# Keeping the channel sums of four images in PSUM across all units, with a smaller flush ring, double-buffered weights and a reworked non-zero count

A Trainium2 kernel in raw Bass, reviewed for correctness before it was run.

## The reference

~~~python
import numpy as np
import jax
import jax.numpy as jnp
def _softmax(x, axis=-1):
    return jax.nn.softmax(x, axis=axis)
def _gelu(x):
    return jax.nn.gelu(x, approximate=True)
def _silu(x):
    return jax.nn.silu(x)
def _sigmoid(x):
    return jax.nn.sigmoid(x)
def _layernorm(x, axis=-1, eps=1e-5):
    m = jnp.mean(x, axis=axis, keepdims=True)
    v = jnp.var(x, axis=axis, keepdims=True)
    return (x - m) / jnp.sqrt(v + eps)
def _scatter_add(tgt, idx, src, axis=0):
    return tgt.at[idx].add(src)
def _segment_sum(src, seg, n):
    return jax.ops.segment_sum(src, seg, n)
kernel_name = 'mk_conv_preact_d1_conv_nchw64_3bdc3f'
def setup_inputs(seed: int = 0):
    np.random.seed(seed)
    _w = jnp.asarray
    def _rec_inputs():
        import jax
        import jax.numpy as jnp
        _gk = jax.random.key(seed)
        x = -7.791e-05 + 0.5477 * jax.random.normal(jax.random.fold_in(_gk, 1), (16, 64, 256, 256), jnp.float32)
        return x
    x = _rec_inputs()
    def _L0_conv_setup():
        import jax, jax.numpy as jnp
        import numpy as np
        EPS = 0.001
        key = jax.random.key(seed)
        k1, k2 = jax.random.split(key)
        B, C, W, H = (16, 64, 256, 256)
        x = jax.random.normal(k1, (B, C, W, H), dtype=jnp.float32)
        keep = (jax.random.uniform(k2, (B, W, H)) < 0.3).astype(jnp.float32)
        x = x * keep[:, None, :, :]
        return {'x': x}
    _L0_conv_all = _L0_conv_setup()
    _L0_conv_in = {k: v for k, v in _L0_conv_all.items() if k in ()}
    del _L0_conv_all
    return {
        "x": x,
    }
def reference(x):
    import jax
    import jax.numpy as jnp
    def _L0_conv_ref(x):
        import jax, jax.numpy as jnp
        import numpy as np
        EPS = 0.001
        B, C, W, H = x.shape
        x1 = x.sum(axis=1)
        m = x1 != 0
        mf = m.astype(x.dtype)
        n = mf.sum(axis=(1, 2))
        Nmax = n.max()
        pad = Nmax - n
        total = (B * Nmax).astype(x.dtype)
        x00 = x[:, :, 0, 0]
        sum_c = jnp.einsum('bcwh,bwh->c', x, mf) + jnp.einsum('bc,b->c', x00, pad)
        mean = sum_c / total
        d = x - mean[None, :, None, None]
        var = (jnp.einsum('bcwh,bwh->c', d * d, mf) + jnp.einsum('bc,b->c', (x00 - mean[None, :]) ** 2, pad)) / total
        inv = 1.0 / jnp.sqrt(var + EPS)
        xn = x * inv[None, :, None, None]
        out = jnp.where(m[:, None, :, :], xn, x)
        has_pad = (pad > 0)[:, None]
        out = out.at[:, :, 0, 0].set(jnp.where(has_pad, x00 * inv[None, :], out[:, :, 0, 0]))
        return out
    def _gn(v, G=32, eps=1e-5):
        B_, C_, H_, W_ = v.shape
        g = v.reshape(B_, G, C_ // G, H_, W_)
        m = jnp.mean(g, axis=(2, 3, 4), keepdims=True)
        s = jnp.var(g, axis=(2, 3, 4), keepdims=True)
        return ((g - m) / jnp.sqrt(s + eps)).reshape(v.shape)
    def _ln_c(v, eps=1e-6):
        m = jnp.mean(v, axis=1, keepdims=True)
        s = jnp.var(v, axis=1, keepdims=True)
        return (v - m) / jnp.sqrt(s + eps)
    def _ln_t(v, eps=1e-5):
        m = jnp.mean(v, axis=-1, keepdims=True)
        s = jnp.var(v, axis=-1, keepdims=True)
        return (v - m) / jnp.sqrt(s + eps)
    def _to_tokens(v):
        B_, C_, H_, W_ = v.shape
        return v.reshape(B_, C_, H_ * W_).transpose(0, 2, 1)
    def _from_tokens(t, like):
        B_, C_, H_, W_ = like.shape
        return t.transpose(0, 2, 1).reshape(B_, C_, H_, W_)
    x = x + _L0_conv_ref(_gn(x))
    return x
_drawn_inputs = setup_inputs
def setup_inputs(seed=0):
    import zlib
    import numpy as np
    out = dict(_drawn_inputs(seed))
    spreads = {}
    factors = {}
    for name, (base, spread) in spreads.items():
        noise = np.random.default_rng([zlib.crc32(name.encode()), seed]).standard_normal(out[name].shape)
        drawn = base * np.exp(spread * noise) if base else spread * noise
        out[name] = jnp.asarray(drawn.astype(out[name].dtype))
    for name, factor in factors.items():
        out[name] = (out[name] * factor).astype(out[name].dtype)
    return out
~~~

## The kernel before

This version passed the check below.

~~~python
from contextlib import ExitStack
import concourse.bass as bass
from concourse import mybir
ALU = mybir.AluOpType
ACT = mybir.ActivationFunctionType
F32 = mybir.dt.float32
U8 = mybir.dt.uint8
I32 = mybir.dt.int32
AX_X = mybir.AxisListType.X
P = 128
GROUPS = 32
GN_EPS = 1e-5
BN_EPS = 1e-3
BLK = 512
HALVES = 2
TILE_IMAGES = 4
RING = 10
FLUSH_BANKS = 7
WEIGHT_PARTS = 4
TRIPLE = 3
def norm_conv_kernel(nc: bass.Bass, x: bass.AP, out: bass.AP):
    B, C, W, H = x.shape
    UNITS = GROUPS
    UNIT_C = C // GROUPS
    ROWS = P // UNIT_C
    N = W * H // ROWS
    BLOCKS = N // BLK
    UNIT_TILES = B // TILE_IMAGES
    TILES = UNITS * UNIT_TILES
    TILE_N = TILE_IMAGES * N
    TILE_BLOCKS = TILE_IMAGES * BLOCKS
    UNIT_BLOCKS = B * BLOCKS
    BLOCK_STATS = 2 * TRIPLE
    FOLDS = 2 * BLOCKS
    FOLD_N = BLK // 2
    assert UNIT_C == 2 and BLOCKS == 2 and ROWS * BLOCKS == P and RING * TILE_N == 10 * 4096
    WEIGHED = B // WEIGHT_PARTS
    SMALLS = 4
    HALF_UNIT = 0.5
    LAST = UNITS - 1
    ADDS_BEFORE = {8: (0, 1, 2, 3, 4), 10: (5,), 12: (6,), 14: (7,), 16: (8, 9, 10), 18: (11,), 20: (12,), 22: (13,), 24: (14, 15)}
    APART = TILE_IMAGES
    def sum_order(u):
        return list(range(B)) if u < LAST else list(range(APART, B)) + list(range(APART))
    x_rows, out_rows = (t.rearrange("b c w h -> b (c w h)").rearrange("b (u p n) -> u p b n", u=UNITS, p=P) for t in (x, out))
    ctx = ExitStack()
    with ctx:
        def sb(name, shape, dt=F32):
            return ctx.enter_context(nc.sbuf_tensor(name, shape, dt))
        def psum(name, shape):
            return ctx.enter_context(nc.psum_tensor(name, shape, F32))
        def sem(name):
            return ctx.enter_context(nc.semaphore(name))
        slots = sb("slots", [P, RING * TILE_N])
        weights = sb("weights", [P, B, ROWS])
        sums = sb("sums", [P, B, BLK])
        stats = sb("stats", [P, 2, UNIT_BLOCKS * BLOCK_STATS])
        group_mean = sb("group_mean", [P, UNITS * B])
        group_rstd = sb("group_rstd", [P, UNITS * B])
        group_bias = sb("group_bias", [P, 2, B])
        out_scale = sb("out_scale", [P, 2, B])
        out_bias = sb("out_bias", [P, 2, B])
        dev = sb("dev", [P, B, FOLDS])
        spread = sb("spread", [P, B, FOLDS])
        by_image = sb("by_image", [P, 6, B])
        var, std, half, guess, newton, rstd_square = (by_image[:, i, :] for i in range(6))
        col = sb("col", [P, 11])
        (z_sum, shifted_sum, var_sum, bn_std, bn_half, bn_guess, bn_newton, bn_inv, n_max, inv_total, bn_mean_col) = (
            col[:, i:i + 1] for i in range(11))
        eps = sb("eps", [P, 2])
        group_avg = sb("group_avg", [P, P])
        chan_avg = sb("chan_avg", [P, P])
        pair_sum = sb("pair_sum", [P, ROWS])
        minus_pair_sum = sb("minus_pair_sum", [P, ROWS])
        unit_matrix = slots[:, (RING - 1) * TILE_N:(RING - 1) * TILE_N + P]
        n_part = sb("n_part", [P, B])
        n_row = sb("n_row", [P, 1])[:, :]
        left_out = sb("left_out", [1, 1], I32)
        HALF = B // HALVES * N
        tile_x, tile_a, tile_b, held, tile_y = (slots[:, i * HALF:(i + 1) * HALF] for i in range(5))
        mask = held[:, 0:HALF // 2].bitcast(U8).rearrange("p (a n) -> p a n", a=HALVES)
        APART_TILE, NOT_ZERO_TILE = TILES - RING, TILES - RING + 1
        not_zero = slots[:, NOT_ZERO_TILE % RING * TILE_N:NOT_ZERO_TILE % RING * TILE_N + B * BLK // 4].bitcast(U8).rearrange(
            "p (k n) -> p k n", k=B)
        first_g = held[:, 6144:6144 + UNITS * B]
        first_work = held[:, 6656:6656 + UNITS * B]
        tile_sums = held[:, 7168:7168 + UNITS * HALVES]
        by_unit = held[:, 7232:7232 + 10 * UNITS].rearrange("p (i t) -> p i t", i=10)
        (total, from_pad, bn_mean, bn_var, all_std, all_half, all_guess, all_newton, all_inv, both) = (
            by_unit[:, i, :] for i in range(10))
        few = held[:, 7680:7680 + 3 * B + 1]
        pad, has_pad, n_image, first_row = few[:, 0:B], few[:, B:2 * B], few[:, 2 * B:3 * B], few[:, 3 * B:3 * B + 1]
        flush = [psum(f"flush{i}", [P, BLK]) for i in range(FLUSH_BANKS)]
        small_ps = psum("small_ps", [P, BLK])
        mean_ps, var_ps = (small_ps[:, i * B * FOLDS:(i + 1) * B * FOLDS] for i in range(2))
        bn_mean_ps, bn_var_ps, count_ps = (small_ps[:, 128 + i:129 + i] for i in range(3))
        consts_ready = sem("consts_ready")
        matrices_ready = sem("matrices_ready")
        loaded = [sem(f"loaded{i}") for i in range(RING)]
        stored = [sem(f"stored{i}") for i in range(RING)]
        summed = sem("summed")
        dve_step = sem("dve_step")
        small_in = sem("small_in")
        small_out = sem("small_out")
        sqrt_in = sem("sqrt_in")
        sqrt_out = sem("sqrt_out")
        rstd_ready = sem("rstd_ready")
        scale_ready = sem("scale_ready")
        weights_ready = sem("weights_ready")
        image_summed = sem("image_summed")
        added = sem("added")
        out_ready = sem("out_ready")
        flag_ready = sem("flag_ready")
        last_loaded = [sem(f"last_loaded{i}") for i in range(TILE_IMAGES)]
        last_stored = sem("last_stored")
        mask_given = sem("mask_given")
        mask_spread = sem("mask_spread")
        tile_loaded = sem("tile_loaded")
        tile_step = sem("tile_step")
        tile_used = sem("tile_used")
        tile_out = sem("tile_out")
        tile_stored = sem("tile_stored")
        CONSTS, MATRICES = 8, 2
        HALF_IMAGES = B // HALVES
        SUM_STEPS, SQUARE_STEPS, OUT_STEPS = 3, 4, 5
        MASK_MOVES = UNIT_C * BLOCKS
        GENERAL_TILES = UNITS * HALVES
        def in_ring(j):
            at = j % RING * TILE_N
            return slots[:, at:at + TILE_N].rearrange("p (i n) -> p i n", i=TILE_IMAGES)
        def in_dram(rows, j):
            i = j % UNIT_TILES * TILE_IMAGES
            return rows[j // UNIT_TILES, :, i:i + TILE_IMAGES, :]
        def image_in_ring(u, i):
            return in_ring(u * UNIT_TILES + i // TILE_IMAGES)[:, i % TILE_IMAGES, :]
        def triples(u):
            return stats[:, u % 2, :].rearrange("p (i f t) -> p i f t", i=B, t=TRIPLE)
        def out_in_ring(u, i):
            return in_ring(APART_TILE)[:, i, :] if u == LAST and i < APART else image_in_ring(u, i)
        def wait_for_sum(engine, u, i):
            engine.wait_ge(image_summed, (u * B + sum_order(u).index(i) + 1) * BLOCKS)
        def added_with(u, i):
            return u * B + sum_order(u).index(i) + 1
        def wait_for_all_stores(engine):
            for j in range(TILES - RING, TILES - UNIT_TILES):
                engine.wait_ge(stored[j % RING], 16 * (j // RING + 1))
            engine.wait_ge(last_stored, 16 * B)
        block = ctx.enter_context(nc.Block())
        @block.sync
        def _(sp):
            for j in range(TILES):
                if j == RING - 1:
                    sp.wait_ge(matrices_ready, MATRICES)
                if j >= RING:
                    sp.wait_ge(stored[j % RING], 16 * (j // RING))
                if j < TILES - 1:
                    sp.dma_start(in_ring(j), in_dram(x_rows, j)).then_inc(loaded[j % RING], 16)
                else:
                    for i in range(TILE_IMAGES):
                        sp.dma_start(in_ring(j)[:, i, :], in_dram(x_rows, j)[:, i, :]).then_inc(last_loaded[i], 16)
            for i in range(B):
                sp.wait_ge(out_ready, LAST * B + i + 1)
                sp.dma_start(out_rows[LAST, :, i, :], out_in_ring(LAST, i)).then_inc(last_stored, 16)
            sp.wait_ge(flag_ready, 1)
            any_left_out = sp.value_load(left_out[0:1, 0:1], min_val=0, max_val=B * W * H)
            wait_for_all_stores(sp)
            with sp.If(any_left_out > 0):
                sp.wait_ge(mask_given, 1)
                for c in range(UNIT_C):
                    for k in range(BLOCKS):
                        into = mask[c * ROWS:(c + 1) * ROWS, :, :].rearrange("p a (i k n) -> p (a i) k n", k=BLOCKS, n=BLK)
                        sp.dma_start(into[:, :, k, :], not_zero[k * ROWS:(k + 1) * ROWS, :, :]).then_inc(mask_spread, 16)
                def half_in_dram(rows, u, a):
                    return rows[bass.ds(u, 1), :, a * HALF_IMAGES:(a + 1) * HALF_IMAGES, :].rearrange("o p i n -> (o p) i n")
                def on_chip(v):
                    return v.rearrange("p (i n) -> p i n", i=HALF_IMAGES)
                for sweep in range(2):
                    with sp.Fori(0, UNITS) as u:
                        for a in range(HALVES):
                            sp.wait_ge(tile_used, u * HALVES + (sweep * GENERAL_TILES + a + 1))
                            sp.dma_start(on_chip(tile_x), half_in_dram(x_rows, u, a)).then_inc(tile_loaded, 16)
                sp.sem_inc(tile_stored, 16)
                with sp.Fori(0, UNITS) as u:
                    for a in range(HALVES):
                        sp.wait_ge(tile_used, u * HALVES + (2 * GENERAL_TILES + a + 1))
                        sp.dma_start(on_chip(tile_x), half_in_dram(x_rows, u, a)).then_inc(tile_loaded, 16)
                        sp.wait_ge(tile_out, u * HALVES + (a + 1))
                        sp.dma_start(half_in_dram(out_rows, u, a), on_chip(tile_y)).then_inc(tile_stored, 16)
                sp.wait_ge(tile_stored, (GENERAL_TILES + 1) * 16)
            sp.nop()
        @block.gpsimd
        def _(pool):
            pool.memset(unit_matrix, HALF_UNIT).then_inc(consts_ready, 1)
            pool.memset(group_avg[:, :], 1.0 / (P * FOLDS)).then_inc(consts_ready, 1)
            pool.memset(chan_avg[:, :], 0.0).then_inc(consts_ready, 1)
            pool.memset(eps[:, 0:1], GN_EPS).then_inc(consts_ready, 1)
            pool.memset(eps[:, 1:2], BN_EPS).then_inc(consts_ready, 1)
            pool.wait_ge(consts_ready, 5)
            pool.affine_select(out=unit_matrix, in_=unit_matrix, compare_op=ALU.is_equal, fill=0.0, base=0,
                               pattern=[[-1, P]], channel_multiplier=1).then_inc(consts_ready, 1)
            for c in range(UNIT_C):
                rows = slice(c * ROWS, (c + 1) * ROWS)
                pool.wait_ge(consts_ready, 6 + c)
                pool.memset(chan_avg[rows, rows], 1.0 / (ROWS * B * FOLDS)).then_inc(consts_ready, 1)
            pool.wait_ge(consts_ready, CONSTS)
            pool.wait_ge(matrices_ready, MATRICES)
            for u in range(UNITS):
                pool.wait_ge(rstd_ready, u + 1)
                matrix = pair_sum if u < LAST else minus_pair_sum
                for first in sorted(range(0, B, WEIGHED), key=sum_order(u).index):
                    if u:
                        wait_for_sum(pool, u - 1, max(range(first, first + WEIGHED), key=sum_order(u - 1).index))
                    at = u * B + first
                    pool.tensor_tensor(weights[:, first:first + WEIGHED, :],
                                       matrix[:, :].unsqueeze(1).to_broadcast([P, WEIGHED, ROWS]),
                                       group_rstd[:, at:at + WEIGHED].unsqueeze(2).to_broadcast([P, WEIGHED, ROWS]),
                                       ALU.mult).then_inc(weights_ready, 1)
            pool.nop()
        @block.scalar
        def _(act):
            act.wait_ge(consts_ready, CONSTS)
            nc.scalar.activation(bn_std, eps[:, 0:1], ACT.Sqrt).then_inc(sqrt_out, 1)
            def put_out(u, i):
                nc.scalar.activation(out_in_ring(u, i), image_in_ring(u, i), ACT.Identity, bias=out_bias[:, u % 2, i:i + 1],
                                     scale=out_scale[:, u % 2, i:i + 1]).then_inc(out_ready, 1)
            def store(u, t):
                j = u * UNIT_TILES + t
                act.wait_ge(out_ready, (j + 1) * TILE_IMAGES)
                act.dma_start(in_dram(out_rows, j), in_ring(j)).then_inc(stored[j % RING], 16)
            for u in range(UNITS):
                act.wait_ge(sqrt_in, u + 1)
                nc.scalar.activation(std, var, ACT.Sqrt, bias=eps[:, 0:1]).then_inc(sqrt_out, 1)
                act.wait_ge(small_out, u * SMALLS + 4)
                nc.scalar.activation(bn_std, bn_var_ps, ACT.Sqrt, bias=eps[:, 1:2]).then_inc(sqrt_out, 1)
                act.wait_ge(scale_ready, (u + 1) * 2)
                for i in range(B):
                    if u == LAST and i == 0:
                        act.wait_ge(stored[APART_TILE % RING], 16 * (APART_TILE // RING + 1))
                    if u < LAST or i >= APART:
                        wait_for_sum(act, u, i)
                    put_out(u, i)
                    if u < LAST and i and i % TILE_IMAGES == 0:
                        store(u, i // TILE_IMAGES - 1)
                if u < LAST:
                    store(u, UNIT_TILES - 1)
            act.wait_ge(flag_ready, 1)
            any_left_out = act.value_load(left_out[0:1, 0:1], min_val=0, max_val=B * W * H)
            with act.If(any_left_out > 0):
                act.wait_ge(sqrt_in, UNITS + 1)
                nc.scalar.activation(all_std, bn_var, ACT.Sqrt).then_inc(sqrt_out, 1)
            act.nop()
        @block.tensor
        def _(pe):
            def small(n, out_, lhsT, rhs, start=True, stop=True):
                pe.wait_ge(small_in, n)
                nc.tensor.matmul(out_, lhsT, rhs, start=start, stop=stop).then_inc(small_out, 1)
            pe.wait_ge(consts_ready, CONSTS)
            pe.wait_ge(matrices_ready, MATRICES)
            def statistics(u):
                small(u * SMALLS + 1, mean_ps, group_avg[:, :], triples(u)[:, :, :, 1])
                small(u * SMALLS + 2, var_ps, group_avg[:, :], spread[:, :, :])
                small(u * SMALLS + 3, bn_mean_ps, chan_avg[:, :], z_sum)
                pe.wait_ge(small_in, u * SMALLS + 4)
                nc.tensor.matmul(bn_var_ps, chan_avg[:, :], var_sum, start=True, stop=False)
                nc.tensor.matmul(bn_var_ps, chan_avg[:, :], shifted_sum, start=False, stop=True).then_inc(small_out, 1)
            def channel_sums(u):
                for at, i in enumerate(sum_order(u)):
                    m = u * B + at
                    bank = flush[m % FLUSH_BANKS]
                    pe.wait_ge(weights_ready, u * WEIGHT_PARTS + at // WEIGHED + 1)
                    if m >= FLUSH_BANKS:
                        pe.wait_ge(added, m + 1 - FLUSH_BANKS)
                    for k in range(BLOCKS):
                        nc.tensor.matmul(bank[k * ROWS:(k + 1) * ROWS, :], weights[:, i, :],
                                         image_in_ring(u, i)[:, k * BLK:(k + 1) * BLK],
                                         start=True, stop=True).then_inc(image_summed, 1)
            for u in range(UNITS):
                statistics(u)
                channel_sums(u)
            small(UNITS * SMALLS + 1, count_ps, group_avg[:, :], n_row)
            pe.wait_ge(flag_ready, 1)
            any_left_out = pe.value_load(left_out[0:1, 0:1], min_val=0, max_val=B * W * H)
            with pe.If(any_left_out > 0):
                small(UNITS * SMALLS + 2, small_ps[:, 0:B], group_avg[:, :], n_part[:, :])
                small(UNITS * SMALLS + 3, small_ps[:, 64:64 + UNITS], chan_avg[:, :], total)
                small(UNITS * SMALLS + 4, small_ps[:, 128:128 + UNITS], chan_avg[:, :], total)
            pe.nop()
        @block.vector
        def _(dve):
            V = nc.vector
            steps = [0]
            def note(ins):
                steps[0] += 1
                ins.then_inc(dve_step, 1)
                return steps[0]
            def link(ins):
                note(ins)
                dve.wait_ge(dve_step, steps[0])
            def product_with_sum(out_, a, b, total_, scale=1.0):
                return V.scalar_tensor_tensor(out=out_, in0=a, scalar=scale, in1=b, op0=ALU.mult, op1=ALU.mult, accum_out=total_)
            def over_folds(v):
                return v.unsqueeze(2).to_broadcast([P, B, FOLDS])
            dve.wait_ge(consts_ready, CONSTS)
            V.tensor_tensor(pair_sum[:, :], unit_matrix[:, 0:ROWS], unit_matrix[:, ROWS:P], ALU.add).then_inc(matrices_ready, 1)
            dve.wait_ge(matrices_ready, 1)
            V.tensor_scalar(minus_pair_sum[:, :], pair_sum[:, :], -1.0, None, ALU.mult).then_inc(matrices_ready, 1)
            def block_stats(u, k):
                j = u * UNIT_TILES + k // TILE_BLOCKS
                if j == TILES - 1 and k % BLOCKS == 0:
                    dve.wait_ge(last_loaded[k % TILE_BLOCKS // BLOCKS], 16)
                elif k % TILE_BLOCKS == 0:
                    dve.wait_ge(loaded[j % RING], 16 * (j // RING + 1))
                source = in_ring(j).rearrange("p i n -> p (i n)")[:, k % TILE_BLOCKS * BLK:(k % TILE_BLOCKS + 1) * BLK]
                last = V.bn_stats(stats[:, u % 2, k * BLOCK_STATS:(k + 1) * BLOCK_STATS], source)
                if k == UNIT_BLOCKS - 1:
                    last.then_inc(summed, 1)
            def add_sums(u, i):
                bank, share = flush[(added_with(u, i) - 1) % FLUSH_BANKS][:, :], group_bias[:, u % 2, i:i + 1]
                wait_for_sum(dve, u, i)
                if u == 0:
                    V.tensor_scalar(sums[:, i, :], bank, share, None, ALU.add).then_inc(added, 1)
                else:
                    dve.wait_ge(added, added_with(u - 1, i))
                    V.scalar_tensor_tensor(out=sums[:, i, :], in0=bank, scalar=share, in1=sums[:, i, :],
                                           op0=ALU.add, op1=ALU.add).then_inc(added, 1)
            def statistics(u, meanwhile):
                at = slice(u * B, (u + 1) * B)
                mean, rstd, bias = group_mean[:, at], group_rstd[:, at], group_bias[:, u % 2, :]
                means, squares = triples(u)[:, :, :, 1], triples(u)[:, :, :, 2]
                dve.wait_ge(summed, u + 1)
                dve.sem_inc(small_in, 1)
                meanwhile(1)
                dve.wait_ge(small_out, u * SMALLS + 1)
                link(V.tensor_reduce(mean, mean_ps.rearrange("p (i f) -> p i f", f=FOLDS), AX_X, ALU.add))
                link(V.tensor_tensor(dev[:, :, :], means, over_folds(mean), ALU.subtract))
                link(V.tensor_tensor(spread[:, :, :], dev[:, :, :], dev[:, :, :], ALU.mult))
                V.scalar_tensor_tensor(out=spread[:, :, :], in0=squares, scalar=1.0 / FOLD_N, in1=spread[:, :, :],
                                       op0=ALU.mult, op1=ALU.add).then_inc(small_in, 1)
                meanwhile(1)
                dve.wait_ge(small_out, u * SMALLS + 2)
                V.tensor_reduce(var, var_ps.rearrange("p (i f) -> p i f", f=FOLDS), AX_X, ALU.add).then_inc(sqrt_in, 1)
                dve.wait_ge(sqrt_in, u + 1)
                had_half = note(V.tensor_scalar(half, var, GN_EPS, -0.5, ALU.add, ALU.mult))
                meanwhile(1)
                dve.wait_ge(sqrt_out, 2 * u + 2)
                link(V.reciprocal(guess, std))
                link(V.tensor_tensor(newton, guess, guess, ALU.mult))
                dve.wait_ge(dve_step, had_half)
                link(V.tensor_tensor(newton, newton, half, ALU.mult))
                link(V.scalar_tensor_tensor(out=rstd, in0=newton, scalar=1.5, in1=guess, op0=ALU.add, op1=ALU.mult))
                product_with_sum(dev[:, :, :], dev[:, :, :], over_folds(rstd), z_sum).then_inc(small_in, 1)
                V.scalar_tensor_tensor(out=bias, in0=mean, scalar=-1.0, in1=rstd, op0=ALU.mult,
                                       op1=ALU.mult).then_inc(rstd_ready, 1)
                link(V.tensor_tensor(rstd_square, rstd, rstd, ALU.mult))
                link(product_with_sum(spread[:, :, :], squares, over_folds(rstd_square), var_sum, 1.0 / FOLD_N))
                meanwhile(1)
                dve.wait_ge(small_in, u * SMALLS + 3)
                dve.wait_ge(small_out, u * SMALLS + 3)
                link(V.tensor_scalar(dev[:, :, :], dev[:, :, :], bn_mean_ps, None, ALU.subtract))
                product_with_sum(spread[:, :, :], dev[:, :, :], dev[:, :, :], shifted_sum).then_inc(small_in, 1)
                meanwhile(2)
                dve.wait_ge(sqrt_out, 2 * u + 3)
                note(V.reciprocal(bn_guess, bn_std))
                link(V.tensor_scalar(bn_half, bn_var_ps, BN_EPS, -0.5, ALU.add, ALU.mult))
                link(V.tensor_scalar(bn_newton, bn_half, bn_guess, bn_guess, ALU.mult, ALU.mult))
                dve.wait_ge(rstd_ready, u + 1)
                link(V.tensor_scalar(bn_inv, bn_newton, 1.5, bn_guess, ALU.add, ALU.mult))
                V.tensor_scalar(out_scale[:, u % 2, :], rstd, bn_inv, 1.0, ALU.mult, ALU.add).then_inc(scale_ready, 1)
                V.tensor_scalar(out_bias[:, u % 2, :], bias, bn_inv, None, ALU.mult).then_inc(scale_ready, 1)
            AHEAD = 6
            for u in range(UNITS):
                for k in range(AHEAD if u else 0, UNIT_BLOCKS):
                    if u:
                        for i in ADDS_BEFORE.get(k, ()):
                            add_sums(u - 1, i)
                    block_stats(u, k)
                ahead = [0]
                def meanwhile(n):
                    if u + 1 < UNITS:
                        for k in range(ahead[0], ahead[0] + n):
                            block_stats(u + 1, k)
                    ahead[0] += n
                statistics(u, meanwhile)
                assert ahead[0] == AHEAD
            def count(i):
                wait_for_sum(dve, LAST, i)
                bank = flush[(added_with(LAST, i) - 1) % FLUSH_BANKS][:, :]
                dve.wait_ge(added, added_with(LAST - 1, i))
                V.scalar_tensor_tensor(out=not_zero[:, i, :], in0=bank, scalar=group_bias[:, LAST % 2, i:i + 1],
                                       in1=sums[:, i, :], op0=ALU.subtract, op1=ALU.not_equal,
                                       accum_out=n_part[:, i:i + 1]).then_inc(added, 1)
            dve.wait_ge(stored[NOT_ZERO_TILE % RING], 16 * (NOT_ZERO_TILE // RING + 1))
            for i in sum_order(LAST):
                count(i)
            dve.wait_ge(added, UNITS * B)
            V.tensor_reduce(n_row, n_part[:, :], AX_X, ALU.add).then_inc(small_in, 1)
            dve.wait_ge(small_out, UNITS * SMALLS + 1)
            V.tensor_scalar(left_out[0:1, 0:1], count_ps[0:1, :], -float(P * FOLDS), float(B * W * H),
                            ALU.mult, ALU.add).then_inc(flag_ready, 1)
            def general():
                wait_for_all_stores(dve)
                dve.sem_inc(mask_given, 1)
                link(V.memset(first_row, 0.0))
                for c in range(UNIT_C):
                    link(V.memset(first_row[c * ROWS:c * ROWS + 1, :], 1.0))
                dve.sem_inc(small_in, 1)
                dve.wait_ge(small_out, UNITS * SMALLS + 2)
                link(V.tensor_scalar(n_image, small_ps[:, 0:B], float(P * FOLDS), None, ALU.mult))
                link(V.tensor_reduce(n_max, n_image, AX_X, ALU.max))
                link(V.tensor_scalar(pad, n_image, -1.0, n_max, ALU.mult, ALU.add))
                link(V.tensor_scalar(has_pad, pad, 0.0, first_row, ALU.is_gt, ALU.mult))
                link(V.tensor_scalar(pad, pad, first_row, None, ALU.mult))
                link(V.tensor_scalar(inv_total, n_max, float(B), 1.0, ALU.mult, ALU.max))
                link(V.reciprocal(inv_total, inv_total))
                dve.wait_ge(mask_spread, 16 * MASK_MOVES)
                def then(k, ins):
                    ins.then_inc(tile_step, 1)
                    dve.wait_ge(tile_step, k)
                def column(table, u, a):
                    return table[:, bass.ds(u * HALVES + a, 1)]
                def tile_g(sweep, u, a, k):
                    dve.wait_ge(tile_loaded, u * (HALVES * 16) + (sweep * GENERAL_TILES + a + 1) * 16)
                    for i in range(HALF_IMAGES):
                        at = bass.ds(u * B + (a * HALF_IMAGES + i), 1)
                        last = V.tensor_scalar(tile_a[:, i * N:(i + 1) * N], tile_x[:, i * N:(i + 1) * N], group_mean[:, at],
                                               group_rstd[:, at], ALU.subtract, ALU.mult)
                    then(k, last)
                def images_of(v):
                    return v.rearrange("p (u i) -> p u i", i=B)
                def over_units(v):
                    return v.unsqueeze(1).to_broadcast([P, UNITS, B])
                def over_batch(first):
                    link(V.tensor_tensor(images_of(first_work), images_of(first), over_units(pad), ALU.mult))
                    link(V.tensor_reduce(from_pad, images_of(first_work), AX_X, ALU.add))
                    halves = tile_sums.rearrange("p (u a) -> p u a", a=HALVES)
                    link(V.tensor_tensor(both, halves[:, :, 0], halves[:, :, 1], ALU.add))
                    link(V.tensor_tensor(total, both, from_pad, ALU.add))
                    dve.sem_inc(small_in, 1)
                dve.sem_inc(tile_used, 1)
                with dve.Fori(0, UNITS) as u:
                    for a in range(HALVES):
                        k = u * (HALVES * SUM_STEPS) + a * SUM_STEPS
                        tile_g(0, u, a, k + 1)
                        then(k + 2, V.tensor_copy(first_g[:, bass.ds(u * B + a * HALF_IMAGES, HALF_IMAGES)],
                                                  tile_a.rearrange("p (i n) -> p i n", n=N)[:, :, 0]))
                        then(k + 3, V.scalar_tensor_tensor(out=tile_b, in0=tile_a, scalar=1.0, in1=mask[:, a, :], op0=ALU.mult,
                                                           op1=ALU.mult, accum_out=column(tile_sums, u, a)))
                        dve.sem_inc(tile_used, 1)
                over_batch(first_g)
                dve.wait_ge(small_out, UNITS * SMALLS + 3)
                link(V.tensor_scalar(bn_mean, small_ps[:, 64:64 + UNITS], float(ROWS * B * FOLDS), inv_total, ALU.mult, ALU.mult))
                BEFORE = GENERAL_TILES * SUM_STEPS
                with dve.Fori(0, UNITS) as u:
                    for a in range(HALVES):
                        k = u * (HALVES * SQUARE_STEPS) + (a * SQUARE_STEPS + BEFORE)
                        tile_g(1, u, a, k + 1)
                        then(k + 2, V.tensor_scalar(tile_b, tile_a, bn_mean[:, bass.ds(u, 1)], None, ALU.subtract))
                        then(k + 3, V.tensor_tensor(tile_a, tile_b, mask[:, a, :], ALU.mult))
                        then(k + 4, V.scalar_tensor_tensor(out=tile_b, in0=tile_a, scalar=1.0, in1=tile_a, op0=ALU.mult,
                                                           op1=ALU.mult, accum_out=column(tile_sums, u, a)))
                        dve.sem_inc(tile_used, 1)
                link(V.tensor_tensor(images_of(first_g), images_of(first_g), bn_mean.unsqueeze(2).to_broadcast([P, UNITS, B]),
                                     ALU.subtract))
                link(V.tensor_tensor(first_g, first_g, first_g, ALU.mult))
                over_batch(first_g)
                dve.wait_ge(small_out, UNITS * SMALLS + 4)
                link(V.tensor_scalar(bn_var, small_ps[:, 128:128 + UNITS], float(ROWS * B * FOLDS), inv_total, ALU.mult, ALU.mult))
                link(V.tensor_scalar(bn_var, bn_var, BN_EPS, None, ALU.add))
                dve.sem_inc(sqrt_in, 1)
                dve.wait_ge(sqrt_out, 2 * UNITS + 2)
                link(V.reciprocal(all_guess, all_std))
                link(V.tensor_tensor(all_newton, all_guess, all_guess, ALU.mult))
                link(V.tensor_tensor(all_newton, all_newton, bn_var, ALU.mult))
                link(V.tensor_scalar(all_newton, all_newton, -0.5, 1.5, ALU.mult, ALU.add))
                link(V.tensor_tensor(all_inv, all_newton, all_guess, ALU.mult))
                firsts = mask.rearrange("p a (i n) -> p (a i) n", n=N)[:, :, 0]
                link(V.tensor_tensor(firsts, firsts, has_pad, ALU.max))
                BEFORE += GENERAL_TILES * SQUARE_STEPS
                with dve.Fori(0, UNITS) as u:
                    for a in range(HALVES):
                        k = u * (HALVES * OUT_STEPS) + (a * OUT_STEPS + BEFORE)
                        tile_g(2, u, a, k + 1)
                        then(k + 2, V.tensor_scalar(tile_b, mask[:, a, :], -1.0, 1.0, ALU.mult, ALU.add))
                        dve.wait_ge(tile_stored, u * (HALVES * 16) + (a + 1) * 16)
                        then(k + 3, V.scalar_tensor_tensor(out=tile_y, in0=mask[:, a, :], scalar=all_inv[:, bass.ds(u, 1)],
                                                           in1=tile_b, op0=ALU.mult, op1=ALU.add))
                        then(k + 4, V.tensor_tensor(tile_b, tile_a, tile_y, ALU.mult))
                        then(k + 5, V.tensor_tensor(tile_y, tile_b, tile_x, ALU.add))
                        dve.sem_inc(tile_used, 1)
                        dve.sem_inc(tile_out, 1)
            dve.wait_ge(flag_ready, 1)
            any_left_out = dve.value_load(left_out[0:1, 0:1], min_val=0, max_val=B * W * H)
            with dve.If(any_left_out > 0):
                general()
            dve.nop()
def kernel(x):
    import numpy as _np
    import concourse.bacc as _bacc
    from concourse.bass_utils import run_bass_kernel_spmd as _run
    nc = _bacc.Bacc("TRN2", target_bir_lowering=False, num_devices=1)
    a = _np.ascontiguousarray(x)
    x_dram = nc.dram_tensor("in_x_dram", a.shape, mybir.dt.from_np(a.dtype), kind="ExternalInput").ap()
    out_dram = nc.dram_tensor("out_0_dram", a.shape, F32, kind="ExternalOutput").ap()
    norm_conv_kernel(nc, x_dram, out_dram)
    r = _run(nc, [{"in_x_dram": a}], core_ids=[0])
    return r.results[0]["out_0_dram"]
~~~

## The change

The mask needs, for every pixel, the sum over all channels of the group-normalised input. Previously each image's partial sum was flushed from PSUM and added to SBUF by the Vector engine in every unit. This version lets every fourth image accumulate in its own PSUM bank over all 32 units, with a second matmul against the negated group mean supplying the bias, so the Vector engine adds only twelve images per unit. The flush ring shrinks to three banks to make room, the weights become double-buffered by unit parity, and the final count compares the kept banks with zero directly.

~~~diff
--- before.py
+++ after.py
@@ -14,10 +14,10 @@
 BLK = 512
 HALVES = 2
 TILE_IMAGES = 4
 RING = 10
-FLUSH_BANKS = 7
-WEIGHT_PARTS = 4
+FLUSH_BANKS = 3
+KEPT_BANKS = 4
 TRIPLE = 3
 def norm_conv_kernel(nc: bass.Bass, x: bass.AP, out: bass.AP):
     B, C, W, H = x.shape
     UNITS = GROUPS
@@ -33,16 +33,22 @@
     BLOCK_STATS = 2 * TRIPLE
     FOLDS = 2 * BLOCKS
     FOLD_N = BLK // 2
     assert UNIT_C == 2 and BLOCKS == 2 and ROWS * BLOCKS == P and RING * TILE_N == 10 * 4096
-    WEIGHED = B // WEIGHT_PARTS
+    EVERY = B // KEPT_BANKS
+    kept = [i for i in range(B) if i % EVERY == EVERY - 1]
+    flushed = [i for i in range(B) if i not in kept]
+    ADDS = len(flushed)
     SMALLS = 4
+    WEIGHT_PARTS = B // EVERY
     HALF_UNIT = 0.5
     LAST = UNITS - 1
-    ADDS_BEFORE = {8: (0, 1, 2, 3, 4), 10: (5,), 12: (6,), 14: (7,), 16: (8, 9, 10), 18: (11,), 20: (12,), 22: (13,), 24: (14, 15)}
+    ADDS_BEFORE = {8: (0, 1, 2), 10: (3,), 12: (4,), 14: (5,), 16: (6, 7), 18: (8,), 20: (9,), 22: (10,), 24: (11,)}
     APART = TILE_IMAGES
     def sum_order(u):
         return list(range(B)) if u < LAST else list(range(APART, B)) + list(range(APART))
+    def flush_order(u):
+        return [i for i in sum_order(u) if i in flushed]
     x_rows, out_rows = (t.rearrange("b c w h -> b (c w h)").rearrange("b (u p n) -> u p b n", u=UNITS, p=P) for t in (x, out))
     ctx = ExitStack()
     with ctx:
         def sb(name, shape, dt=F32):
@@ -51,10 +57,10 @@
             return ctx.enter_context(nc.psum_tensor(name, shape, F32))
         def sem(name):
             return ctx.enter_context(nc.semaphore(name))
         slots = sb("slots", [P, RING * TILE_N])
-        weights = sb("weights", [P, B, ROWS])
-        sums = sb("sums", [P, B, BLK])
+        weights = sb("weights", [P, 2, B, ROWS])
+        sums = sb("sums", [P, ADDS, BLK])
         stats = sb("stats", [P, 2, UNIT_BLOCKS * BLOCK_STATS])
         group_mean = sb("group_mean", [P, UNITS * B])
         group_rstd = sb("group_rstd", [P, UNITS * B])
         group_bias = sb("group_bias", [P, 2, B])
@@ -70,8 +76,9 @@
         eps = sb("eps", [P, 2])
         group_avg = sb("group_avg", [P, P])
         chan_avg = sb("chan_avg", [P, P])
         pair_sum = sb("pair_sum", [P, ROWS])
+        minus_mean = sb("minus_mean", [P, 2, B])
         minus_pair_sum = sb("minus_pair_sum", [P, ROWS])
         unit_matrix = slots[:, (RING - 1) * TILE_N:(RING - 1) * TILE_N + P]
         n_part = sb("n_part", [P, B])
         n_row = sb("n_row", [P, 1])[:, :]
@@ -90,8 +97,9 @@
             by_unit[:, i, :] for i in range(10))
         few = held[:, 7680:7680 + 3 * B + 1]
         pad, has_pad, n_image, first_row = few[:, 0:B], few[:, B:2 * B], few[:, 2 * B:3 * B], few[:, 3 * B:3 * B + 1]
         flush = [psum(f"flush{i}", [P, BLK]) for i in range(FLUSH_BANKS)]
+        stay = [psum(f"stay{i}", [P, BLK]) for i in range(KEPT_BANKS)]
         small_ps = psum("small_ps", [P, BLK])
         mean_ps, var_ps = (small_ps[:, i * B * FOLDS:(i + 1) * B * FOLDS] for i in range(2))
         bn_mean_ps, bn_var_ps, count_ps = (small_ps[:, 128 + i:129 + i] for i in range(3))
         consts_ready = sem("consts_ready")
@@ -109,8 +117,9 @@
         weights_ready = sem("weights_ready")
         image_summed = sem("image_summed")
         added = sem("added")
         out_ready = sem("out_ready")
+        counted = sem("counted")
         flag_ready = sem("flag_ready")
         last_loaded = [sem(f"last_loaded{i}") for i in range(TILE_IMAGES)]
         last_stored = sem("last_stored")
         mask_given = sem("mask_given")
@@ -139,9 +148,9 @@
             return in_ring(APART_TILE)[:, i, :] if u == LAST and i < APART else image_in_ring(u, i)
         def wait_for_sum(engine, u, i):
             engine.wait_ge(image_summed, (u * B + sum_order(u).index(i) + 1) * BLOCKS)
         def added_with(u, i):
-            return u * B + sum_order(u).index(i) + 1
+            return u * ADDS + flush_order(u).index(i) + 1
         def wait_for_all_stores(engine):
             for j in range(TILES - RING, TILES - UNIT_TILES):
                 engine.wait_ge(stored[j % RING], 16 * (j // RING + 1))
             engine.wait_ge(last_stored, 16 * B)
@@ -203,19 +212,23 @@
                 pool.wait_ge(consts_ready, 6 + c)
                 pool.memset(chan_avg[rows, rows], 1.0 / (ROWS * B * FOLDS)).then_inc(consts_ready, 1)
             pool.wait_ge(consts_ready, CONSTS)
             pool.wait_ge(matrices_ready, MATRICES)
+            def weigh(u, first, n, matrix):
+                at = u * B + first
+                return pool.tensor_tensor(weights[:, u % 2, first:first + n, :], matrix.unsqueeze(1).to_broadcast([P, n, ROWS]),
+                                          group_rstd[:, at:at + n].unsqueeze(2).to_broadcast([P, n, ROWS]), ALU.mult)
             for u in range(UNITS):
                 pool.wait_ge(rstd_ready, u + 1)
-                matrix = pair_sum if u < LAST else minus_pair_sum
-                for first in sorted(range(0, B, WEIGHED), key=sum_order(u).index):
-                    if u:
-                        wait_for_sum(pool, u - 1, max(range(first, first + WEIGHED), key=sum_order(u - 1).index))
-                    at = u * B + first
-                    pool.tensor_tensor(weights[:, first:first + WEIGHED, :],
-                                       matrix[:, :].unsqueeze(1).to_broadcast([P, WEIGHED, ROWS]),
-                                       group_rstd[:, at:at + WEIGHED].unsqueeze(2).to_broadcast([P, WEIGHED, ROWS]),
-                                       ALU.mult).then_inc(weights_ready, 1)
+                if u >= 2:
+                    wait_for_sum(pool, u - 2, B - 1)
+                parts = [list(range(w * EVERY, (w + 1) * EVERY)) for w in range(WEIGHT_PARTS)]
+                for part in sorted(parts, key=lambda part: sum_order(u).index(part[0])):
+                    if u < LAST:
+                        weigh(u, part[0], EVERY, pair_sum[:, :]).then_inc(weights_ready, 1)
+                    else:
+                        weigh(u, part[0], EVERY - 1, minus_pair_sum[:, :]).then_inc(weights_ready, 1)
+                        weigh(u, part[-1], 1, pair_sum[:, :]).then_inc(weights_ready, 1)
             pool.nop()
         @block.scalar
         def _(act):
             act.wait_ge(consts_ready, CONSTS)
@@ -264,17 +277,28 @@
                 nc.tensor.matmul(bn_var_ps, chan_avg[:, :], var_sum, start=True, stop=False)
                 nc.tensor.matmul(bn_var_ps, chan_avg[:, :], shifted_sum, start=False, stop=True).then_inc(small_out, 1)
             def channel_sums(u):
                 for at, i in enumerate(sum_order(u)):
-                    m = u * B + at
-                    bank = flush[m % FLUSH_BANKS]
-                    pe.wait_ge(weights_ready, u * WEIGHT_PARTS + at // WEIGHED + 1)
-                    if m >= FLUSH_BANKS:
-                        pe.wait_ge(added, m + 1 - FLUSH_BANKS)
+                    if u < LAST:
+                        pe.wait_ge(weights_ready, u * WEIGHT_PARTS + at // EVERY + 1)
+                    else:
+                        pe.wait_ge(weights_ready, u * WEIGHT_PARTS + at // EVERY * 2 + (2 if i in kept else 1))
+                    if i in kept:
+                        bank = stay[kept.index(i)]
+                    else:
+                        m = u * ADDS + flush_order(u).index(i)
+                        bank = flush[m % FLUSH_BANKS]
+                        if m >= FLUSH_BANKS:
+                            pe.wait_ge(added, m + 1 - FLUSH_BANKS)
                     for k in range(BLOCKS):
-                        nc.tensor.matmul(bank[k * ROWS:(k + 1) * ROWS, :], weights[:, i, :],
-                                         image_in_ring(u, i)[:, k * BLK:(k + 1) * BLK],
-                                         start=True, stop=True).then_inc(image_summed, 1)
+                        into, weight = bank[k * ROWS:(k + 1) * ROWS, :], weights[:, u % 2, i, :]
+                        source = image_in_ring(u, i)[:, k * BLK:(k + 1) * BLK]
+                        if i in kept:
+                            nc.tensor.matmul(into, weight, source, start=u == 0, stop=False)
+                            nc.tensor.matmul(into, weight, minus_mean[:, u % 2, i:i + 1].to_broadcast([P, BLK]),
+                                             start=False, stop=u == LAST).then_inc(image_summed, 1)
+                        else:
+                            nc.tensor.matmul(into, weight, source, start=True, stop=True).then_inc(image_summed, 1)
             for u in range(UNITS):
                 statistics(u)
                 channel_sums(u)
             small(UNITS * SMALLS + 1, count_ps, group_avg[:, :], n_row)
@@ -314,15 +338,16 @@
                 last = V.bn_stats(stats[:, u % 2, k * BLOCK_STATS:(k + 1) * BLOCK_STATS], source)
                 if k == UNIT_BLOCKS - 1:
                     last.then_inc(summed, 1)
             def add_sums(u, i):
+                at = flushed.index(i)
                 bank, share = flush[(added_with(u, i) - 1) % FLUSH_BANKS][:, :], group_bias[:, u % 2, i:i + 1]
                 wait_for_sum(dve, u, i)
                 if u == 0:
-                    V.tensor_scalar(sums[:, i, :], bank, share, None, ALU.add).then_inc(added, 1)
+                    V.tensor_scalar(sums[:, at, :], bank, share, None, ALU.add).then_inc(added, 1)
                 else:
                     dve.wait_ge(added, added_with(u - 1, i))
-                    V.scalar_tensor_tensor(out=sums[:, i, :], in0=bank, scalar=share, in1=sums[:, i, :],
+                    V.scalar_tensor_tensor(out=sums[:, at, :], in0=bank, scalar=share, in1=sums[:, at, :],
                                            op0=ALU.add, op1=ALU.add).then_inc(added, 1)
             def statistics(u, meanwhile):
                 at = slice(u * B, (u + 1) * B)
                 mean, rstd, bias = group_mean[:, at], group_rstd[:, at], group_bias[:, u % 2, :]
@@ -331,8 +356,9 @@
                 dve.sem_inc(small_in, 1)
                 meanwhile(1)
                 dve.wait_ge(small_out, u * SMALLS + 1)
                 link(V.tensor_reduce(mean, mean_ps.rearrange("p (i f) -> p i f", f=FOLDS), AX_X, ALU.add))
+                note(V.tensor_scalar(minus_mean[:, u % 2, :], mean, -1.0, None, ALU.mult))
                 link(V.tensor_tensor(dev[:, :, :], means, over_folds(mean), ALU.subtract))
                 link(V.tensor_tensor(spread[:, :, :], dev[:, :, :], dev[:, :, :], ALU.mult))
                 V.scalar_tensor_tensor(out=spread[:, :, :], in0=squares, scalar=1.0 / FOLD_N, in1=spread[:, :, :],
                                        op0=ALU.mult, op1=ALU.add).then_inc(small_in, 1)
@@ -370,10 +396,10 @@
             AHEAD = 6
             for u in range(UNITS):
                 for k in range(AHEAD if u else 0, UNIT_BLOCKS):
                     if u:
-                        for i in ADDS_BEFORE.get(k, ()):
-                            add_sums(u - 1, i)
+                        for m in ADDS_BEFORE.get(k, ()):
+                            add_sums(u - 1, flushed[m])
                     block_stats(u, k)
                 ahead = [0]
                 def meanwhile(n):
                     if u + 1 < UNITS:
@@ -383,17 +409,22 @@
                 statistics(u, meanwhile)
                 assert ahead[0] == AHEAD
             def count(i):
                 wait_for_sum(dve, LAST, i)
-                bank = flush[(added_with(LAST, i) - 1) % FLUSH_BANKS][:, :]
-                dve.wait_ge(added, added_with(LAST - 1, i))
-                V.scalar_tensor_tensor(out=not_zero[:, i, :], in0=bank, scalar=group_bias[:, LAST % 2, i:i + 1],
-                                       in1=sums[:, i, :], op0=ALU.subtract, op1=ALU.not_equal,
-                                       accum_out=n_part[:, i:i + 1]).then_inc(added, 1)
+                if i in kept:
+                    V.tensor_scalar(not_zero[:, i, :], stay[kept.index(i)][:, :], 0.0, 0.0, ALU.not_equal, ALU.add,
+                                    accum_out=n_part[:, i:i + 1]).then_inc(counted, 1)
+                else:
+                    bank = flush[(added_with(LAST, i) - 1) % FLUSH_BANKS][:, :]
+                    dve.wait_ge(added, added_with(LAST - 1, i))
+                    V.scalar_tensor_tensor(out=not_zero[:, i, :], in0=bank, scalar=group_bias[:, LAST % 2, i:i + 1],
+                                           in1=sums[:, flushed.index(i), :], op0=ALU.subtract, op1=ALU.not_equal,
+                                           accum_out=n_part[:, i:i + 1]).then_inc(added, 1)
             dve.wait_ge(stored[NOT_ZERO_TILE % RING], 16 * (NOT_ZERO_TILE // RING + 1))
             for i in sum_order(LAST):
                 count(i)
-            dve.wait_ge(added, UNITS * B)
+            dve.wait_ge(counted, len(kept))
+            dve.wait_ge(added, UNITS * ADDS)
             V.tensor_reduce(n_row, n_part[:, :], AX_X, ALU.add).then_inc(small_in, 1)
             dve.wait_ge(small_out, UNITS * SMALLS + 1)
             V.tensor_scalar(left_out[0:1, 0:1], count_ps[0:1, :], -float(P * FOLDS), float(B * W * H),
                             ALU.mult, ALU.add).then_inc(flag_ready, 1)
~~~

## The check

The check is the build for the chip, then a run in the instruction-level simulator with its race detector on. The run must end, and the outputs must be finite and agree with the reference within bounds. The ways it can end:

A. it passes
B. a data race: two accesses to the same memory (SBUF, PSUM or DRAM) that nothing orders, a PSUM bank conflict among them
C. a semaphore race: a wait that different increments can meet, or an increment or clear that is not ordered with a wait and can change what the wait sees
D. deadlock or hang: instructions wait on each other for ever, whether the build finds the cycle, the simulator stops, or the run times out
E. NaN or inf turns up in an output or on the way
F. wrong values: finite, but they differ from the reference by more than the check allows
G. a read of memory that was never written or still holds another tile's data, or an access out of bounds
H. the build refuses the kernel: no space, an operand or instruction that the hardware rules do not allow, or a check of the builder such as low-precision accumulation
I. the chip stops the program with an error

## The review, before the run

**Space.** PSUM holds 3 flush, 4 stay and 1 small bank, which is 8 of 8. In SBUF, `weights` grows by 4096 B per partition, `sums` shrinks by 8192 B and `minus_mean` adds 128 B, so the total is below the version that built.

**Flush ring.** `kept` is 3, 7, 11, 15, which leaves `ADDS` = 12.
- PE uses bank `m % 3` after `added >= m - 2`. That is the add of `m - 3`, the bank's last user.
- `added_with` numbers adds by `flush_order`, which is the order of both `add_sums` and `count`.
- `ADDS_BEFORE` lists 0 to 11 once each, all at k ≥ 8, within the loop's range from 6. The final wait of 384 equals 32 × 12.

**Deadlock.** Three banks are tighter than seven.
- In unit u, image 7 needs adds 0–2 (k=8 of loop u+1), image 11 needs adds 3–5 (k≤14), and image 15 needs adds 6–8 (k≤18).
- Blocks of unit u+1 load tiles whose ring predecessors are unit u-2 tiles 2 and 3 and unit u-1 tiles 0 and 1. The latest of these needs image 8 of unit u-1, whose adds ran in loop u.
- Both `statistics(u+1)` on PE and the ACT square roots need all of unit u summed. That needs only adds up to index 8, and the DVE issues all twelve before it enters those statistics.
- In the last unit, the order is 4..15, 0..3. `count(7)` waits only for PE work that needs no further add, and image 8 needs the add of `count(4)`. No cycle closes.

**Weights.** Pool reuses a parity after `wait_for_sum(pool, u - 2, B - 1)`, which covers all 32 increments of that unit. `weights_ready` rises by 4 per unit and by 8 in the last. PE's `at // EVERY * 2 + (2 if i in kept else 1)` matches the negative-then-positive pair per part, and the parts are sorted in `sum_order`.

**`minus_mean`.**
- Its write is only `note`d, but the next `link` waits for a count that includes it. The path to PE then runs through `rstd_ready` and `weights_ready`.
- Reuse at u+2 follows `add_sums(u+1, …)` waits on `image_summed`, so PE has passed unit u.

**`image_summed`.** A kept image issues four matmuls but increments twice, on the second of each pair. ACT's in-place overwrite waits for both. The source-reading matmul carries no increment, but PE completes in order, and the old `bn_var_ps` pair relied on the same thing.

**Accumulation.** `start=u == 0` is issued once per 64-partition half. The Trainium skill's PSUM page gives the cleared region as bank × written quadrants, so the second half's start leaves the first alone. No other group touches a stay bank. DVE reads it only after the last unit's sum, and every element was written at u = 0.

**Numerics.** `pair_sum` holds 0.5 per channel, so the second matmul adds 0.5·2·(−mean)·rstd, the same as `group_bias`. Kept images use `pair_sum` in the last unit too, so comparing with 0.0 is right. An occasional different exact zero would scale one pixel by about 0.9995 or not, well within tolerance.

**Count.** `n_part` gets all 16 columns, ordered by `counted` ≥ 4 and `added` ≥ 384 before the reduce. The `not_zero` slot is still guarded by its store. With no zeros, 128·8192/512 = 2048, times −512, plus 1048576, gives `left_out` = 0.

**Least trusted.** The new instruction forms deserve the least trust.
- One is `V.tensor_scalar(... 0.0, 0.0, ALU.not_equal, ALU.add, accum_out=...)` with a uint8 output. Whether `ALU.add` is the reduction or a second elementwise op, adding 0.0 gives the same count. The skill's VectorE pages recognise an accumulator form of this instruction.
- The other is the step-0 moving operand `minus_mean[...].to_broadcast([P, BLK])`. Its shape is [128, 512] against [128, 64] weights, and only a builder rule could object.

Chances: A 86%, B 3%, C 1%, D 2%, E 1%, F 2%, G 1%, H 3%, I 1%.

Forecast: A

## The result

The version passed the check. It also gave the right result on a Trainium2 chip.

## An earlier try

An earlier version of this change failed with a data race:

~~~text
PsumBankConflict: PSUM bank conflict (core 0): DVE READ(stay1) and the earlier PE WRITE(stay1) both use PSUM bank 4, partitions 64-95, and nothing orders them: the earlier instruction is PE instruction #1410 and engine DVE is only synchronized with PE instructions through #1409. Two engines may not access one 2048-byte PSUM bank within the same 32-partition quadrant at the same time, reads included and whether or not their bytes overlap (here partitions 64-127 on PE and 0-127 on DVE): the bank is one single-ported RAM per partition and the hardware does not arbitrate. On trn2 the NEFF runs to completion and NRT reports TRAINIUM_NC_ERROR_TYPE_PSUM_COLLISION (NRT_EXEC_COMPLETED_WITH_ERR, code 1004), a colliding read can return corrupted data and a colliding Activation or DVE write is mostly dropped; measured for every pairing of a PE write, an Activation read or write and a DVE read or write in one block, clean across quadrants and across banks. Order the two with a semaphore wait, or put them on different banks. (neuron-cc's scheduler fences such pairs, in a pass concourse does not run; Tile serializes the accesses to each PSUM bank.)
[cut]
~~~

From that version to this one:

~~~diff
--- before.py
+++ after.py
@@ -283,19 +283,21 @@
                     else:
                         pe.wait_ge(weights_ready, u * WEIGHT_PARTS + at // EVERY * 2 + (2 if i in kept else 1))
                     if i in kept:
-                        bank, first, final = stay[kept.index(i)], u == 0, u == LAST
+                        bank = stay[kept.index(i)]
                     else:
                         m = u * ADDS + flush_order(u).index(i)
-                        bank, first, final = flush[m % FLUSH_BANKS], True, True
+                        bank = flush[m % FLUSH_BANKS]
                         if m >= FLUSH_BANKS:
                             pe.wait_ge(added, m + 1 - FLUSH_BANKS)
                     for k in range(BLOCKS):
-                        nc.tensor.matmul(bank[k * ROWS:(k + 1) * ROWS, :], weights[:, u % 2, i, :],
-                                         image_in_ring(u, i)[:, k * BLK:(k + 1) * BLK],
-                                         start=first, stop=final and i not in kept).then_inc(image_summed, 1)
+                        into, weight = bank[k * ROWS:(k + 1) * ROWS, :], weights[:, u % 2, i, :]
+                        source = image_in_ring(u, i)[:, k * BLK:(k + 1) * BLK]
                         if i in kept:
-                            nc.tensor.matmul(bank[k * ROWS:(k + 1) * ROWS, :], weights[:, u % 2, i, :],
-                                             minus_mean[:, u % 2, i:i + 1].to_broadcast([P, BLK]), start=False, stop=final)
+                            nc.tensor.matmul(into, weight, source, start=u == 0, stop=False)
+                            nc.tensor.matmul(into, weight, minus_mean[:, u % 2, i:i + 1].to_broadcast([P, BLK]),
+                                             start=False, stop=u == LAST).then_inc(image_summed, 1)
+                        else:
+                            nc.tensor.matmul(into, weight, source, start=True, stop=True).then_inc(image_summed, 1)
             for u in range(UNITS):
                 statistics(u)
                 channel_sums(u)
~~~

## Which parts matter

Each of these was run through the same check:

- the change without its part at lines 374 to 395 (from `for i in ADDS_BEFORE.get(k, ()):`) of the kernel before: was refused by the build ("ValueError: 3 is not in list /   line 530, in kernel: norm_conv_kernel(nc, x_dram, out_dram) /   line 312, in norm_conv_kernel: @block.vector")

## Why

**The bank read in the last unit.** This is the place that an earlier try decides. A kept image now issues four matmuls but raises `image_summed` only twice. Each increment sits on the bias matmul, `start=False, stop=u == LAST).then_inc(image_summed, 1)`, the last write to its half.

PE matmuls complete in program order, so `wait_for_sum(dve, LAST, i)` in `count` covers all four. The earlier try put the increment on the source matmul and left the bias matmul after it without one. The second half's bias matmul then had nothing behind it that the wait covered.

The tool's numbers fit a count of matmuls alone:
- One unit has 5 in `statistics`, 12·2 for flushed images and 4·4 for kept ones, which is 45.
- Thirty-one units give 1395, and the last `statistics` brings 1400.
- Images 4, 5 and 6 bring 1406, and image 7 takes 1407 to 1410.

So #1410 is image 7's bias matmul for partitions 64–127 of `stay1`, and #1409 is the source matmul that carried the increment. Image 7 is the first kept image in `sum_order(LAST)`. The first half was covered, because the second half's signalled matmul follows it.

**Numbering of the adds.** `ADDS_BEFORE` now holds positions 0 to 11, and `add_sums(u - 1, flushed[m])` turns a position into an image. With the old lines back, k = 8 passes images 0, 1, 2 and k = 10 passes 3, a kept image. `flushed.index(i)` then raises "3 is not in list". That run put back the whole stretch, so it does not test the new `count` on its own.

Both `added_with(u, i) - 1` and PE's `m` are `u * ADDS + flush_order(u).index(i)`, so they name the same one of three banks. Leaving `u * B` in `added_with` would put DVE on other banks in two units of three and would ask for more adds than exist (not run).

**Three flush banks.** PE stands at `pe.wait_ge(added, m + 1 - FLUSH_BANKS)`, and the add it needs lies three flushes earlier in the DVE's list. All twelve adds of a unit come before the next `statistics` on the DVE. In the last unit `count(7)` needs no later add, and image 8 needs only the add of `count(4)`.

**Weights.** Pool reuses a parity after `wait_for_sum(pool, u - 2, B - 1)`. In the last unit `weights_ready` climbs from 124 to 132, and PE's largest wait is 124 + 3·2 + 2 = 132.

**Accumulation.** `start=u == 0` fires once per 64-partition half. The Trainium skill's PSUM page says such a start clears only the quadrants written in that bank, so the second half's start spares the first.

**What the runs leave open.** Kept sums reach the output only through `ALU.not_equal` against zero. A wrong bias sign would still leave nearly every pixel non-zero and could well pass (not run). The bias arithmetic, 0.5·2·(−mean)·rstd, therefore rests on reading. Nothing shown says whether `general()` was ever taken.

## On a chip

The version gave the right result on a Trainium2 chip, so the simulator's verdict is borne out for these inputs. The skill's PSUM page says that written-bits persist from earlier kernels; in the code, the `start=u == 0` matmuls clear them for each kept bank. Nothing shown tells whether the `any_left_out > 0` branch ran on the chip, and the output would hardly show a wrong kept sum there either.

## The review in hindsight

The forecast was right. The deciding step is "A kept image issues four matmuls but increments twice, on the second of each pair", joined to "PE completes in order". The earlier try differs from this version in exactly that placement.

The aim could have been better in one place. The next sentence draws the conclusion for "ACT's in-place overwrite", which needs only the source matmul. The access that depends on the second matmul through this semaphore alone is the DVE's read of the `stay` bank in `count`, which the review covers only with "DVE reads it only after the last unit's sum". It also gave least trust to the instruction forms, although the signal on the pair was the more fragile spot.

The numerics paragraph reaches the right formula. It does not note that the output could hardly expose a wrong one.

## What to carry to other kernels

When a change adds a second matmul to a bank, check that the completion increment sits on the last write, not on the one that used to be last. The matmul before may go without an increment, because PE completes in order; the one after may not, unless something else orders the reader behind it, such as a wait for an increment on a later matmul or on a PE drain. When a list of images becomes a list of positions, follow every user of the index. When a value reaches the output only through a test against zero, a passing run says little about the value, so work its arithmetic out by hand.
